# A change to a kernel

A Trainium2 kernel in raw Bass. Each change is traced through the code before it is run; then its result is given, and at the end why.

## The inputs

From the reference program:

~~~python
kernel_name = 'mk_seq_postln_d1_jaxref_r4_fa05a4'
~~~

The reference program's inputs, by name, type and shape:

~~~text
L0_attn_x: float32 [8, 1024, 256]
L0_attn_Wq: float32 [256, 256]
L0_attn_bq: float32 [256]
L0_attn_Wk: float32 [256, 256]
L0_attn_bk: float32 [256]
L0_attn_Wv: float32 [256, 256]
L0_attn_bv: float32 [256]
L0_attn_Wo: float32 [256, 256]
L0_attn_bo: float32 [256]
L0_ffn_router_w0: float32 [256, 32]
L0_ffn_wg0: float32 [32, 256, 128]
L0_ffn_wu0: float32 [32, 256, 128]
L0_ffn_wd0: float32 [32, 128, 256]
L0_ffn_router_w1: float32 [256, 32]
L0_ffn_wg1: float32 [32, 256, 128]
L0_ffn_wu1: float32 [32, 256, 128]
L0_ffn_wd1: float32 [32, 128, 256]
~~~

## The kernel

This version passes the check below. Parts that the changes do not touch are left out, as marked.

~~~python
import numpy as np
import math
import concourse.bass as bass
from concourse import mybir
from contextlib import ExitStack
F32, BF16, I32, U32 = mybir.dt.float32, mybir.dt.bfloat16, mybir.dt.int32, mybir.dt.uint32
F32R = mybir.dt.float32r
ALU, ACT, AX = mybir.AluOpType, mybir.ActivationFunctionType, mybir.AxisListType
P = 128
L, D, H, DH = 1024, 256, 16, 16
DC = D // P
G = 4
HALF = 512
KC = L // P
# ... lines 15 to 33 left out
NE, HID, NG, TOPK = 32, 128, 2, 2
RSQRT_SEED = 0x5F3759DF
def n_tiles(tokens):
    return (tokens * TOPK + NE * (P - 1)) // P
def n_early(tokens):
    return -(-((tokens - L) * TOPK - NE * (P - 1)) // P)
def n_covered(b):
    return ((b + 1) * L * TOPK + NE * (P - 1)) // P
def const_layout(nb):
    at, out = 0, {}
    for name, width in (("ident", P), ("iota", max(n_tiles(nb * L), nb * NE)), ("scan", KC), ("pid", 1), ("spots", TOPK)):
# ... lines 45 to 48 left out
WCHUNK = 8
# ... lines 50 to 55 left out
def schedule(nb):
    b_jobs, a_jobs = {}, {}
    put = lambda jobs, t, *job: jobs.setdefault(t, []).append(job)
    for b in range(nb):
        start, end = SPB * b, SPB * (b + 1)
        for u in range(UPB):
            put(b_jobs, start + STEPS * u - 4, "M", UPB * b + u)
        for c, at in enumerate((start - 56, start - 33 if b else start - 24)):
            for q in range(QUARTERS):
                put(b_jobs, at + q, "Q", b, c, q)
                put(b_jobs, at + QUARTERS + q, "K", b, c, q)
        for i in range(KC):
            put(b_jobs, start - 7 + i, "V", b, i)
        if b == nb - 1:
            continue
        at = chain_at(nb, b)
        for i in range(KC):
            put(a_jobs, at["O"] + i, "O", b, i)
        for i in range(KC // 2):
            put(b_jobs, at["T"] + i // at["rate"], "T", b, i)
            put(a_jobs, at["L"] + i // at["rate"], "L", b, i)
        put(a_jobs, at["R"], "R", b)
    put(a_jobs, chain_at(nb, nb - 2)["E"], "E")
# ... lines 79 to 82 left out
        at = dict(O=22, norm=23, scale=39, T=48, L=50, x1=48, top2=57, exp=67, route=73, choose=74, marks=75, R=78, ranks=79,
                  rank_sums=80, choices=86)
        rate = 1
    else:
        at = dict(O=22, norm=23, scale=38, T=40, L=41, x1=40, top2=43, exp=45, route=46, choose=46, marks=47, R=48, ranks=49,
                  rank_sums=50, choices=52, table=53, E=55)
        rate = 2
    return dict({name: end + t for name, t in at.items()}, rate=rate)
def list_at(nb, b, t):
    if b < nb - 3:
        return SPB * (b + 2) + (27 if t < KC - 2 else 38) + LISTS * t, 1
    if b == nb - 3:
        return SPB * (b + 2) + 26 + LISTS * t // 2, 2
    return SPB * (b + 1) + 54 + t, 2
# ... lines 97 to 103 stand in the diff
QUARTER = L // QUARTERS
HEADS, LONE_HEADS = (0, 2, 1, 3), (0, 1, 2, 3)
MAX_STEPS, NORM_STEPS, TOP_STEPS, ROUTE_STEPS, RANK_STEPS = 2, 2 * KC + 13, 2 * KC * NG + 2, 8, 11
SPLIT_STEPS = 8
SPILL_STEPS = 5
LAST_RANK_STEPS = 13
NXG, NXT, NY, NBK = 10, 3, 6, 4
# ... lines 111 to 113 left out
FIRST_AT, LAST_AT, ADD_LAG = 9, 7, 4
AHEAD = 8
NGU, HT_LAG, DOWN_LAG = 3, 2, 3
# ... lines 117 to 123 left out
def scatter_rows(pool, source, g, kk, index, dram):
    return pool.indirect_dma_start(dram["rows"][g], bass.IndirectOffsetOnAxis(ap=index, axis=0), source, None)
def program(nc, nb, dram, cols, width):
# ... lines 127 to 135 left out
    NT = n_tiles(tokens)
    N = NG * NT
# ... lines 138 to 155 left out
    with ExitStack() as ctx:
        ps = lambda name, shape: ctx.enter_context(nc.psum_tensor(name, shape, F32))
        sem = lambda name: ctx.enter_context(nc.semaphore(name))
# ... lines 159 to 168 left out
        keep = {
            "rank": sb("rank", [P, TOPK, NG, 2 * KC]),
            "expert": sb("expert", [P, TOPK, NG, 2 * KC]),
            "listed": sb("listed", [P, TOPK, NG, 2 * KC], I32),
# ... lines 173 to 175 left out
            "tag": sb("tag", [P, TOPK, nb * KC, TAG]),
        }
        early_row = sb("early_row", [2, P], I32)
        WGU, WD, WE = NE * DC * 2 * HID, D, NE // WCHUNK
        w0_at = kept.at
        w1_at = w0_at + 4 * (WGU + (NE + WE) * WD) + 576
# ... lines 182 to 185 left out
        w_q, w_k, w_v = (sb(n, [P, DC, D]) for n in ("w_q", "w_k", "w_v"))
# ... lines 187 to 260 left out
        s_par, s_xt, s_y = sem("parameters_in"), sem("x_t_in"), sem("y_in")
        s_set, s_ones = sem("constants_made"), sem("ones_made")
        s_bfill, s_bdrain = sem("b_filled"), sem("b_drained")
        s_afill, s_adrain = sem("a_filled"), sem("a_drained")
        s_pv, s_ocp = sem("pv_done"), sem("o_copied")
        s_den = sem("den_moved")
        s_oraw = sem("o_raw_out")
        s_swap, s_parts = sem("swapped_in"), sem("parts_out")
        s_pool, s_mask = sem("pool_step"), sem("upper_parts_made")
        s_stack = [sem(f"stack_in{i}") for i in range(NSTK)]
        s_mrow = sem("max_rows_in")
        s_max, s_recip, s_norm = sem("max_parts_made"), sem("reciprocals_made"), sem("norm_step")
        s_scaled = sem("rows_scaled")
        s_top, s_route, s_rank = sem("top2_step"), sem("route_step"), sem("rank_step")
        s_x1 = sem("x1_out")
        s_eexp = sem("router_exp")
        s_blank, s_spill = sem("blank_out"), sem("spill_step")
        s_stage, s_marked = [sem(f"stage_in{i}") for i in range(2)], sem("stage_marked")
        s_list = [sem(f"rows_listed{i}") for i in range(2)]
        s_table, s_owner = sem("table_step"), sem("owners_made")
# ... lines 281 to 284 left out
        con = lambda name: consts[:, cols[name][0]:cols[name][0] + cols[name][1]]
# ... lines 286 to 313 left out
        def rotate(eng, b, c, which):
# ... lines 315 to 319 left out
            eng.tensor_tensor(f[:, :], f[:, :], trig[:, 0, :], ALU.mult).then_inc(s_pool, 1)
            eng.tensor_tensor(swapped, swapped, trig[:, 1, :], ALU.mult).then_inc(s_pool, 1)
# ... lines 322 to 343 left out
        def norm_o(eng, b):
# ... lines 345 to 347 left out
            for c in range(DC):
                o = o_feat[b % 2][:, c, :]
                eng.tensor_tensor(o, o, o_den[:, c, :], ALU.mult).then_inc(s_pool, 1)
                eng.wait_ge(s_pool, at + 2 * c + 1)
                eng.tensor_scalar(o, o, bias[:, 2, c:c + 1], None, ALU.add).then_inc(s_pool, 1)
        def choose(pool, b):
# ... lines 354 to 362 left out
            pool.tensor_scalar(weight(0), by(denom[:, :]), 0.5, None, ALU.mult).then_inc(s_route, 1)
            for kk in range(TOPK):
                pool.tensor_copy(keep["expert"][:, kk, :, half], by(top_idx[:, :, kk])).then_inc(s_route, 1)
            pool.wait_ge(s_route, at + 5)
            pool.tensor_tensor(weight(1), by(exps[:, n * NE:]), weight(0), ALU.mult).then_inc(s_route, 1)
        def rank_sums(pool, b):
# ... lines 369 to 375 left out
            pool.tensor_tensor(get(totals[:, :]), get(totals[:, :]),
                              keep["counts"][:, b, :, :].unsqueeze(3).to_broadcast([P, NG, NE, KC]), ALU.add).then_inc(s_rank, 1)
# ... lines 378 to 383 left out
            pool.tensor_tensor(ii, rr, hot[0][:, :, :, :], ALU.mult).then_inc(s_rank, 1)
            pool.wait_ge(s_rank, at + 7)
            pool.tensor_tensor(rr, rr, hot[1][:, :, :, :], ALU.mult).then_inc(s_rank, 1)
# ... lines 387 to 397 left out
        def spread_inverse(eng, b, heads):
# ... lines 399 to 401 left out
            for h in heads:
                lo = h % (P // DH) * DH
                eng.dma_start(o_den[lo:lo + DH, h * DH // P, :],
                              dram["inv"][b, h:h + 1, :].to_broadcast([DH, L])).then_inc(s_den, 16)
# ... lines 406 to 417 left out
        def attention_sync(sp):
# ... lines 419 to 478 left out
            def blank(i):
# ... lines 480 to 483 left out
                if at == 0:
                    spill = dram["rows"][g][NE * region(nb):, :].rearrange("(e r) w -> r e w", e=2)
                    sp.dma_start(spill[0:P], blank_row[:, :].unsqueeze(1).to_broadcast([P, 2, ROW])).then_inc(s_blank, 16)
# ... lines 487 to 565 left out
        def attention_gpsimd(pool):
# ... lines 567 to 579 left out
            for _, name, args in pool_order:
# ... lines 581 to 598 left out
                elif name == "list":
# ... lines 600 to 606 left out
                    pool.tensor_copy(rows[:, :, D:ROW], keep["tag"][:, :, m, :]).then_inc(s_marked, 1)
                    pool.wait_ge(s_marked, m + 1)
                    step, rate = list_at(nb, b, t)
                    for n, (g, kk) in enumerate((g, kk) for g in range(NG if b < nb - 2 else 1) for kk in range(TOPK)):
                        pool.wait_ge(s_pv, min(step - 1 + n // rate, n_steps))
                        scatter_rows(pool, rows[:, kk, :], g, kk, listed[:, kk, g, at:at + 1], dram).then_inc(s_list[t % 2], 16)
        def attention_scalar(act):
# ... lines 614 to 628 left out
            def values(b, i):
# ... lines 630 to 632 left out
                act.activation(v_sb[b % 2][:, i * H * VW:(i + 1) * H * VW].rearrange("p (h d) -> p h d", d=VW)[:, :, 0:DH],
                               src[:, 0:D].rearrange("p (h d) -> p h d", d=DH), ACT.Copy).then_inc(s_bdrain, 1)
# ... lines 635 to 647 left out
            for t in range(first, steps_end):
                if t == k_step(0, 0) + 1:
                    first_stack()
                for k in range(2):
                    if 0 <= t < n_steps:
                        for j in heads_of(t)[2 * k:2 * k + 2]:
# ... lines 654 to 656 left out
                            act.activation(probs[t % NPR][:, j, :], src[:, :], ACT.Exp,
                                           scale=float(DH) ** -0.5).then_inc(s_bdrain, 1)
# ... lines 659 to 685 left out
        def attention_tensor(pe):
# ... lines 687 to 728 left out
            def maxima_rows(u):
# ... lines 730 to 733 left out
                pe.transpose(out[0:G * KC * NPART, 0:P], max_parts[:, :, :, :].rearrange("p s i n -> p (s i n)"),
                             con("ident")).then_inc(s_bfill, 1)
# ... lines 736 to 758 left out
            def early_owners():
                out = a_tile()
                pe.wait_ge(s_owner, 1)
                pe.transpose(out[0:2, 0, 0:P], early_owner[:, :], con("ident")).then_inc(s_afill, 1)
# ... lines 763 to 800 left out
            for t in range(first, steps_end):
                if t == 0:
                    pe.wait_ge(s_set, NSET)
# ... lines 804 to 835 left out
        def attention_vector(vec):
# ... lines 837 to 841 left out
            def add_heads(b, i):
                src = arrived()
                vec.wait_ge(s_pool, pool_no[("bias_y", (b,))] + 1)
                vec.tensor_tensor(y[:, i, :], src[:, 0, 0:D], y[:, i, :], ALU.add).then_inc(s_adrain, 1)
# ... lines 846 to 875 left out
            def norm(b):
# ... lines 877 to 888 left out
                vec.scalar_tensor_tensor(shift[:, :], mean_var[:, :, 0], -1.0, rstd[:, :], ALU.mult, ALU.mult).then_inc(s_norm, 1)
                yield 1
            def top2(b):
# ... lines 892 to 901 left out
                vec.tensor_tensor(shifted[:, 0:n * NE].rearrange("p (a e) -> p a e", e=NE), logits[:, :, :],
                                  top_val[:, :, 0:1].to_broadcast([P, n, NE]), ALU.subtract).then_inc(s_top, 1)
# ... lines 904 to 915 left out
            def marks(b):
                half = slice(b % 2 * KC, (b % 2 + 1) * KC)
                vec.wait_ge(s_route, ROUTE_STEPS * b + 6)
                for kk in range(TOPK):
                    vec.tensor_tensor(hot[kk][:, :, :, :],
                                      con("iota")[:, 0:NE].unsqueeze(1).unsqueeze(1).to_broadcast([P, NG, KC, NE]),
                                      keep["expert"][:, kk, :, half].unsqueeze(3).to_broadcast([P, NG, KC, NE]),
                                      ALU.is_equal).then_inc(s_route, 1)
                    yield 6
            def ranks(b):
# ... lines 926 to 928 left out
                vec.tensor_tensor_scan(incl[:, :], scan_bf[:, :], totals[:, :], 0.0, ALU.mult, ALU.add).then_inc(s_rank, 1)
# ... lines 930 to 934 left out
            def ranks_of_choices(b):
# ... lines 936 to 940 left out
                vec.tensor_reduce(keep["rank"][:, 0, :, half], ii, AX.X, ALU.add).then_inc(s_rank, 1)
                yield 6
                vec.tensor_reduce(keep["rank"][:, 1, :, half], rr, AX.X, ALU.add).then_inc(s_rank, 1)
# ... lines 944 to 948 left out
                vec.scalar_tensor_tensor(listed[:, :, :, half], keep["expert"][:, :, :, half], float(region(nb)),
                                         keep["rank"][:, :, :, half], ALU.mult, ALU.add).then_inc(s_rank, 1)
# ... lines 951 to 961 left out
            chores.append((chain_at(nb, nb - 2)["table"], 7, early_table()))
            def between(t):
# ... lines 964 to 966 left out
                elif t >= SPB * (nb - 1):
                    room = 4
                elif "O" in held:
# ... lines 970 to 972 left out
                while True:
# ... lines 974 to 976 left out
                    chore = min(ready, key=lambda x: (x[1] != 0, x[0]))
                    cost = next(chore[2], None)
                    if cost is None:
                        chores.remove(chore)
                    else:
# ... lines 982 to 993 stand in the diff
                upper(vec, 0, 0, which)
            for which in range(2):
                lower(vec, 0, 0, which)
            for t in range(first, steps_end):
                ta = t + LEAD
# ... lines 999 to 1006 left out
                for name, *args in a_jobs.get(t, []):
                    if name == "O":
                        add_heads(*args)
                    elif name == "L":
                        take_logits(*args)
                    elif name == "R":
# ... lines 1013 to 1024 left out
        y_rows = [sb(f"y_rows{i}", [P, D]) for i in range(NY)]
        back = [sb(f"back{i}", [P, TOPK, ROW]) for i in range(NBK)]
        more = Region(o_feat_at, o_feat_at + 16 * L)
        back += [more.tensor(f"back{i}", [P, TOPK, ROW]) for i in range(NBK, 2 * NBK)]
        spare = sb("spare", [P, 2, NG, P])
        owner_row = [sb(f"owner_row{g}", [4, P], I32) for g in range(NG)]
        stats2, mean_var2 = sb("stats2", [P, 2, KC, 6]), sb("mean_var2", [P, 2, KC, 2])
        rstd2, half_var2, newton2, shift2 = (sb(n, [P, 2, KC]) for n in ("rstd2", "half_var2", "newton2", "shift2"))
        spot = [sb(f"spot{i}", [P, 1], I32) for i in range(NSP)]
        weights0, weights1 = Region(w0_at, w1_at), Region(w1_at, t_at)
        w_gu = [weights0.tensor("w_gu0", [P, WGU]), weights1.tensor("w_gu1", [P, WGU])]
        w_d = weights0.tensor("w_d", [P, (NE + WE) * WD])
# ... lines 1037 to 1043 stand in the diff
        cuts_in = [cut_room.tensor(f"cuts_in{h}", [P, P]) for h in range(2)]
        spare_at = cut_room.tensor("spare_at", [P, 2])
        def table_room(room, S, halves):
            return dict(whole=room("whole", [P, S], I32), bounds=room("bounds", [P, NE + S]), ones=room("table_ones", [P, S]),
                        width=room("width", [P, S]), ends=room("ends", [P, S]), off=room("off", [P, S]),
                        below=room("below", [P, halves, S]), picked=room("picked", [P, halves, S]),
# ... lines 1050 to 1058 left out
        def owner_table(vec, g, early):
# ... lines 1060 to 1066 left out
            each = lambda x, n: x.unsqueeze(1).to_broadcast([P, halves, n])
            of_tile = lambda x, n: x.unsqueeze(2).to_broadcast([P, halves, n])
# ... lines 1069 to 1078 left out
            if g == 0:
                step(vec.tensor_scalar(whole[:, 0:NE], keep["counts"][:, nb - 1, 0, :], float(P), float(-P), ALU.max, ALU.add))
                if not early:
                    step(vec.tensor_scalar(whole[:, NE:S], keep["counts"][:, nb, 0, :], float(P), -1.0, ALU.max, ALU.add))
            else:
                step(vec.tensor_scalar(whole.rearrange("p (b e) -> p b e", e=NE), keep["counts"][:, 1:nb + 1, 1, :], float(P + 1), -1.0,
# ... lines 1085 to 1092 left out
            step(vec.tensor_tensor_scan(ends, ones_s, width, 0.0, ALU.mult, ALU.add))
# ... lines 1094 to 1096 left out
            for h in range(halves):
                step(vec.tensor_scalar(ids[:, h:h + 1], con("pid"), float(h * P), None, ALU.add))
# ... lines 1099 to 1103 left out
            step(vec.tensor_scalar(seg, seg, float(S - 1), None, ALU.min))
            yield
            step(vec.tensor_tensor(below, each(con("iota")[:, 0:S], S), of_tile(seg, S), ALU.is_equal))
            yield
            step(vec.tensor_tensor(picked, below, each(off, S), ALU.mult))
# ... lines 1109 to 1117 left out
            step(vec.tensor_tensor(part, mine, each(con("iota")[:, 0:NE], NE), ALU.mult))
# ... lines 1119 to 1123 left out
            step(vec.tensor_scalar(first, first, float(P), float(2 * P), ALU.mult, ALU.add))
            yield
            if not early:
                step(vec.tensor_tensor(part, mine, each(keep["counts"][:, nb, g, :], NE), ALU.mult))
# ... lines 1128 to 1130 left out
                step(vec.tensor_tensor(part, mine, each(keep["spill"][:, g, :], NE), ALU.mult))
# ... lines 1132 to 1136 left out
                step(vec.scalar_tensor_tensor(moved, held, float(region(nb)), moved, ALU.is_gt, ALU.mult))
# ... lines 1138 to 1142 left out
            step(vec.scalar_tensor_tensor(row, expert, float(region(nb)), first, ALU.mult, ALU.add))
            yield
            vec.tensor_scalar(row, row, float(-P), None, ALU.add).then_inc(s_owner if early else s_cuts, 1)
# ... lines 1146 to 1151 left out
        for job, slot in ([(("O", i), O_AT + i) for i in range(KC)] + [(("T", i), T_AT + i) for i in range(KC // 2)]
                          + [(("L", i), L_AT + i) for i in range(KC // 2)] + [(("R", i), R_AT + i) for i in range(2)]
                          + [((name, g), OWNER_AT[g] + i) for g in range(NG) for i, name in ((0, "W"), (2, "C"))]):
            assert slot not in c_jobs and slot >= max(c_jobs, default=0)
            c_no[job] = len(c_no)
# ... lines 1157 to 1165 stand in the diff
        assert all(use_no[0, t] < use_no[1, t] for t in range(TT))
        in_ring = [n for n, (_, which, t) in enumerate(uses) if not (which and t >= TT - KC)]
        place_of = {n: i for i, n in enumerate(in_ring)}
        added = lambda n: sum(TOPK if which else 1 for _, which, _ in uses[:n + 1])
        s_use = [sem(f"ring_in{i}") for i in range(len(ring))]
        s_end = [sem(f"end_in{i}") for i in range(KC)]
        use_full = {}
        full = [0] * len(ring)
        for n in in_ring:
            full[place_of[n] % len(ring)] += 16
            use_full[n] = full[place_of[n] % len(ring)]
        s_w0, s_d0 = sem("w_gu0_in"), sem("w_d0_in")
        s_w1, s_d1 = [sem(f"w_gu1_in{c}") for c in range(WCHUNK)], [sem(f"w_d1_in{c}") for c in range(WCHUNK)]
        s_cuts = sem("cuts_step")
        s_x = [sem(f"x_rows_in{i}") for i in range(NXG)]
        s_tx, s_xc = sem("x_transposed"), sem("x_cols_made")
        s_gu, s_silu, s_hid = sem("gate_up_done"), sem("gate_made"), sem("hidden_made")
        s_ht, s_htc, s_down, s_yr = sem("hidden_transposed"), sem("hidden_t_made"), sem("down_done"), sem("y_rows_made")
        s_placed = [sem(f"y_placed{i}") for i in range(NY)]
        s_again, s_remarked = [sem(f"stage_again{i}") for i in range(2 * NBK)], sem("stage_remarked")
        s_listed = [sem(f"stage_listed{i}") for i in range(2 * NBK)]
        s_cfill, s_cdrain = sem("chain_filled"), sem("chain_drained")
        s_add, s_norm2, s_stat = sem("row_added"), sem("norm2_step"), sem("row_statistics")
        s_scales, s_fin, s_out = sem("scales_ready"), sem("normalised"), sem("out_written")
        SLOTS = out_at(nb - 1) + 1
        HT_FROM = NT + FIRST_AT
        last_order = [*range(NBK, KC), *range(NBK)]
        relist = [(1, nb - 2, t) for t in range(KC)] + [(g, nb - 1, t) for g in range(NG) for t in last_order]
        staged_at = [t if b == nb - 1 else t % NBK for _, b, t in relist]
# ... lines 1195 to 1200 left out
        def load_gate_up(sp, g, c):
            w = WE * DC * 2 * HID
            sp.dma_start(w_gu[g][:, c * w:(c + 1) * w],
                         dram[f"w_gu{g}"][:, c * WE:(c + 1) * WE].rearrange("p e c s h -> p (e c s h)")).then_inc(s_w1[c] if g else s_w0, 16)
        def load_down(sp, g, c):
# ... lines 1206 to 1211 stand in the diff
            for i in range(NY):
                placed(eng, n - i)
        def list_used(eng, m):
            eng.wait_ge(s_listed[staged_at[m]], 16 * TOPK * use_of_place[m])
        def all_listed(eng, n):
            for m in range(max(0, n - KC), n):
                list_used(eng, m)
        def owner_at(n):
            if n < EARLY:
                return early_row, 0, 1, n
            g, i = divmod(n, NT)
            return owner_row[g], i // P, 2 + i // P, i % P
        def owners_known(eng, n):
            if n == 0:
                eng.wait_ge(s_adrain, na_all)
            elif n == EARLY:
                eng.wait_ge(s_cdrain, c_no["W", 0] + 1)
            elif n == NT:
                eng.wait_ge(s_cdrain, c_no["W", 1] + 1)
        def load_rows(sp, n):
            g = n // NT
# ... lines 1233 to 1237 left out
            elif n == 2:
                attention_over(sp)
            elif n == EARLY:
                all_listed(sp, 2 * KC)
            elif n == NT:
                all_listed(sp, 3 * KC)
            if n >= NXG:
                if n - NXG < NT:
# ... lines 1246 to 1252 left out
        def finish_sync(sp):
            def load_stage(m):
                g, b, t = relist[m]
                n, i = b * KC + t, staged_at[m]
                if use_of_place[m] > 1:
                    sp.wait_ge(s_listed[i], 16 * TOPK * (use_of_place[m] - 1))
                sp.dma_start(back[i][:, :, 0:D], dram["x1"][n * P:(n + 1) * P, :].unsqueeze(1).to_broadcast([P, TOPK, D])
# ... lines 1260 to 1285 left out
            def weights():
                for i, c in enumerate((0, 1, 4, 5, 6, 7, 2, 3)):
                    yield W1_AT + 6 * i
                    if i == 0:
                        sp.wait_ge(s_cdrain, len(c_no))
                        load_down(sp, 1, 0)
                    if c == 2:
# ... lines 1293 to 1302 stand in the diff
                    if n == 0:
                        sp.wait_ge(s_gu, NT)
                        stored(sp, NT - 1)
                    if which == 0:
                        rows = dram["y"][0]
                    else:
                        rows = dram["y"][1]
                        if t % KC == 0:
                            stored(sp, NT + n_covered(t // KC) - 1)
                    rows = rows[t * P * TOPK:(t + 1) * P * TOPK, :].rearrange("(p k) d -> p k d", k=TOPK)
                    if n in place_of:
                        r = place_of[n] % len(ring)
                        if place_of[n] >= len(ring):
                            sp.wait_ge(s_add, added(in_ring[place_of[n] - len(ring)]))
                        sp.dma_start(ring[r], rows).then_inc(s_use[r], 16)
                    else:
                        if t % KC == 0:
                            sp.wait_ge(s_gu, N)
                        sp.dma_start(at_end[t % KC], rows).then_inc(s_end[t % KC], 16)
            def written():
# ... lines 1323 to 1329 stand in the diff
                if n < N:
                    load_rows(sp, n)
                for run in going:
                    run(n - AHEAD)
            sp.wait_ge(s_out, 16 * nb)
        def finish_gpsimd(pool):
            def place_y(n):
                pool.wait_ge(s_yr, n + 1)
                pool.indirect_dma_start(dram["y"][n // NT],
                                        bass.IndirectOffsetOnAxis(ap=spot[n % NSP][:, :], axis=0),
                                        y_rows[n % NY][:, :], None).then_inc(s_placed[n % NY], 16)
            def mark(m):
# ... lines 1342 to 1344 left out
                pool.tensor_copy(back[i][:, :, D:ROW], keep["tag"][:, :, n, :]).then_inc(s_remarked, 1)
            def scatter(m, kk):
                g, b, t = relist[m]
                half, i = b % 2 * KC + t, staged_at[m]
                scatter_rows(pool, back[i][:, kk, :], g, kk, listed[:, kk, g, half:half + 1], dram).then_inc(s_listed[i], 16)
# ... lines 1350 to 1379 left out
        def finish_scalar(act):
# ... lines 1381 to 1393 left out
            def rows_out(m):
                act.wait_ge(s_down, m + 1)
                if m == NT:
                    act.wait_ge(s_yr, NT)
                if m >= NY:
                    placed(act, m - NY)
                act.activation(y_rows[m % NY][:, :], y_bank(m)[:, 0:D], ACT.Copy).then_inc(s_yr, 1)
# ... lines 1401 to 1437 left out
            for n in range(SLOTS):
# ... lines 1439 to 1443 left out
                if NT <= n - DOWN_LAG < N:
                    rows_out(n - DOWN_LAG)
# ... lines 1446 to 1449 left out
        def finish_tensor(pe):
            b = nb - 1
            def transpose_x(n):
# ... lines 1453 to 1457 left out
                for dc in range(DC):
                    ins = pe.transpose(ps_x[n % 2][:, dc, :], x_rows[n % NXG][:, dc * P:(dc + 1) * P], con("ident"))
                ins.then_inc(s_tx, 1)
            def gate_up(n, e):
                g, i = divmod(n, NT)
                if n == 0:
                    pe.wait_ge(s_w0, 16 * WCHUNK)
                elif g == 1 and i < NE and i % WE == 0:
                    pe.wait_ge(s_w1[i // WE], 16)
# ... lines 1467 to 1474 left out
            def transpose_h(n):
                pe.wait_ge(s_hid, n + 1)
                if n > 0:
                    pe.wait_ge(s_htc, n)
                pe.transpose(ps_h[:, 0:P], hidden[n % NGU][:, :], con("ident")).then_inc(s_ht, 1)
            def down(n, e):
# ... lines 1481 to 1486 stand in the diff
                if n == TWO_Y + 1:
                    pe.wait_ge(s_cdrain, len(c_no))
                elif n > 0:
                    pe.wait_ge(s_yr, n if n <= TWO_Y else n - 1)
                pe.matmul(y_bank(n)[:, 0:D], hidden_t[n % 2][:, :], w_d[:, bass.ds(e * D + down_at(g), D)],
                          start=True, stop=True).then_inc(s_down, 1)
            def project_out(i):
                pe.wait_ge(s_norm2, 2 * DC)
                for c in range(DC):
                    ins = pe.matmul(ps_id[:, 0:D], o_feat[b % 2][:, c, i * P:(i + 1) * P], w_o[:, c, :],
                                    start=c == 0, stop=c == DC - 1)
                ins.then_inc(s_cfill, 1)
            def transpose_x1(i):
                pe.wait_ge(s_scaled, KC * b + 2 * (i + 1))
                for a in range(2):
                    for dc in range(DC):
                        at = (a * DC + dc) * P
                        ins = pe.transpose(ps_id[:, at:at + P], y[:, 2 * i + a, dc * P:(dc + 1) * P], con("ident"))
# ... lines 1505 to 1511 left out
            def count(i):
                pe.wait_ge(s_route, ROUTE_STEPS * nb)
                for kk in range(TOPK):
                    ins = pe.matmul(ps_id[:, :], (ones_bf, tri_bf)[i][:, :], hot[kk][:, :, :, :].rearrange("p g t e -> p (g t e)"),
                                    start=kk == 0, stop=kk == TOPK - 1)
                ins.then_inc(s_cfill, 1)
            def owners(g):
                pe.wait_ge(s_cuts, 3 * g + 1)
                pe.transpose(ps_id[0:4, 0:P], owner_of[g][:, :, :].rearrange("p w h -> p (w h)"), con("ident")).then_inc(s_cfill, 1)
# ... lines 1521 to 1525 left out
            def chain(n):
# ... lines 1527 to 1531 left out
                elif name == "T":
                    transpose_x1(i)
                elif name == "L":
                    route(i)
                elif name == "R":
                    count(i)
                elif name == "W":
# ... lines 1539 to 1549 left out
            for n in range(N + DOWN_LAG):
# ... lines 1551 to 1556 left out
                if 0 <= n - DOWN_LAG:
                    down(n - DOWN_LAG, expert.pop(n - DOWN_LAG))
# ... lines 1559 to 1562 left out
        def finish_vector(vec):
# ... lines 1564 to 1569 left out
            def drains():
                for i in range(KC):
# ... lines 1572 to 1575 left out
                    vec.tensor_tensor(y[:, i, :], ps_id[:, 0:D], y[:, i, :], ALU.add).then_inc(s_cdrain, 1)
# ... lines 1577 to 1588 left out
                for g in range(NG):
# ... lines 1590 to 1596 left out
                    vec.scalar_tensor_tensor(to, ps_id[:, 0:2 * P].rearrange("p (h n) -> p h n", h=2), con("pid"), to,
                                             ALU.is_gt, ALU.mult).then_inc(s_cdrain, 1)
            def chain():
# ... lines 1600 to 1605 left out
                for c in range(DC):
                    o = o_feat[b % 2][:, c, :]
                    vec.tensor_tensor(o, o, o_den[:, c, :], ALU.mult).then_inc(s_norm2, 1)
# ... lines 1609 to 1627 left out
                vec.scalar_tensor_tensor(shift[:, :], mean_var[:, :, 0], -1.0, rstd[:, :], ALU.mult, ALU.mult).then_inc(s_norm, 1)
# ... lines 1629 to 1636 left out
                vec.tensor_tensor(shifted[:, 0:n_log * NE].rearrange("p (a e) -> p a e", e=NE), logits[:, :, :],
                                  top_val[:, :, 0:1].to_broadcast([P, n_log, NE]), ALU.subtract).then_inc(s_top, 1)
# ... lines 1639 to 1666 left out
                vec.tensor_tensor_scan(incl[:, :], scan_bf[:, :], totals[:, :], 0.0,
                                       ALU.mult, ALU.add).then_inc(s_rank, 1)
# ... lines 1669 to 1672 left out
                vec.tensor_tensor(get(totals[:, :]), get(totals[:, :]),
                                  keep["counts"][:, b, :, :].unsqueeze(3).to_broadcast([P, NG, NE, KC]), ALU.add).then_inc(s_rank, 1)
# ... lines 1675 to 1682 left out
                vec.scalar_tensor_tensor(move[:, :, :], keep["counts"][:, nb, :, :], float(region(nb)), number, ALU.is_gt,
                                         ALU.mult).then_inc(s_spill, 1)
# ... lines 1685 to 1687 left out
                vec.tensor_tensor(move[:, :, :], number, spilling[:, :].unsqueeze(2).to_broadcast([P, NG, NE]), ALU.is_equal).then_inc(s_spill, 1)
                vec.wait_ge(s_spill, 3)
                vec.tensor_scalar(move[:, :, :], move[:, :, :], float(SPILL), float((NE + 1) * region(nb) - home(nb)), ALU.mult, ALU.add).then_inc(s_spill, 1)
                vec.wait_ge(s_spill, 4)
                vec.scalar_tensor_tensor(move[:, :, :], number, float(-region(nb)), move[:, :, :], ALU.mult, ALU.add).then_inc(s_spill, 1)
# ... lines 1693 to 1695 left out
                vec.tensor_scalar(far, rr, float(region(nb)), None, ALU.is_ge).then_inc(s_rank, 1)
                vec.wait_ge(s_rank, at + 6)
                vec.tensor_tensor(far, far, keep["spill"][:, :, :].unsqueeze(2).to_broadcast([P, NG, KC, NE]),
                                  ALU.mult).then_inc(s_rank, 1)
# ... lines 1700 to 1703 left out
                vec.tensor_tensor(ii, rr, hot[0][:, :, :, :], ALU.mult).then_inc(s_rank, 1)
                yield R_AT + 6
                vec.wait_ge(s_rank, at + 9)
                vec.tensor_tensor(rr, rr, hot[1][:, :, :, :], ALU.mult).then_inc(s_rank, 1)
                vec.tensor_reduce(keep["rank"][:, 0, :, half], ii, AX.X, ALU.add).then_inc(s_rank, 1)
                yield R_AT + 7
                vec.wait_ge(s_rank, at + 10)
                vec.tensor_reduce(keep["rank"][:, 1, :, half], rr, AX.X, ALU.add).then_inc(s_rank, 1)
# ... lines 1712 to 1714 left out
                vec.scalar_tensor_tensor(listed[:, :, :, half], keep["expert"][:, :, :, half], float(region(nb)),
                                         keep["rank"][:, :, :, half], ALU.mult, ALU.add).then_inc(s_rank, 1)
# ... lines 1717 to 1719 left out
                for g in range(NG):
# ... lines 1721 to 1727 left out
                    for h in range(2):
                        vec.tensor_scalar(cuts_in[h][:, :], con("ident"), again_of[g][:, h:h + 1], None, ALU.mult).then_inc(s_cuts, 1)
                        vec.tensor_scalar(spare_at[:, h:h + 1], con("pid"), float(tokens * TOPK + h * P * P), None, ALU.add).then_inc(s_table, 1)
                    table_steps[0] += 2
                    vec.wait_ge(s_table, table_steps[0])
                    for h in range(2):
                        vec.tensor_scalar(spare[:, h, g, :], con("iota")[:, 0:P], float(P), spare_at[:, h:h + 1],
                                          ALU.mult, ALU.add).then_inc(s_table, 1)
                    table_steps[0] += 2
            def tile_work(n):
                if n < N:
# ... lines 1739 to 1752 left out
                    vec.scalar_tensor_tensor(hidden[n % NGU][:, :], gate[n % NGU][:, :], tag[:, 1 + g:2 + g],
                                             ps_g[n % NGU][:, HID:2 * HID], ALU.mult, ALU.mult).then_inc(s_hid, 1)
# ... lines 1755 to 1760 left out
                if 0 <= n - DOWN_LAG < NT:
# ... lines 1762 to 1765 left out
                    vec.scalar_tensor_tensor(y_rows[m % NY][:, :], x_rows[m % NXG][:, 0:D], 1.0 / TOPK, y_bank(m)[:, 0:D],
                                             ALU.mult, ALU.add).then_inc(s_yr, 1)
            def combined():
                for n, (slot, which, t) in enumerate(uses):
# ... lines 1770 to 1781 left out
                    for kk in range(TOPK):
                        if kk:
                            vec.wait_ge(s_add, added(n) - TOPK + kk)
                        vec.tensor_tensor(acc[:, t, :], rows[:, kk, :], acc[:, t, :], ALU.add).then_inc(s_add, 1)
                    vec.wait_ge(s_add, added(n))
                    vec.bn_stats(stats2[:, t // KC % 2, t % KC, :], acc[:, t, :]).then_inc(s_stat, 1)
            def scales():
                for b in range(nb):
# ... lines 1790 to 1805 left out
                    vec.scalar_tensor_tensor(shift[:, :], mean_var[:, :, 0], -1.0, rstd[:, :], ALU.mult, ALU.mult).then_inc(s_scales, 1)
# ... lines 1807 to 1834 left out
def inverse_root(vec, s_done, at, var, rstd, half_var, scratch):
# ... lines 1836 to 1841 left out
    vec.tensor_scalar(rstd[:, :].bitcast(I32), rstd[:, :].bitcast(I32), -1.0, float(RSQRT_SEED), ALU.mult, ALU.add).then_inc(s_done, 1)
    yield 1
    for i in range(3):
        vec.wait_ge(s_done, at + 3 + 3 * i)
        vec.tensor_tensor(scratch[:, :], rstd[:, :], rstd[:, :], ALU.mult).then_inc(s_done, 1)
        yield 1
        vec.wait_ge(s_done, at + 4 + 3 * i)
        vec.scalar_tensor_tensor(scratch[:, :], scratch[:, :], -0.5, half_var[:, :], ALU.mult, ALU.mult).then_inc(s_done, 1)
        yield 1
        vec.wait_ge(s_done, at + 5 + 3 * i)
        vec.scalar_tensor_tensor(rstd[:, :], scratch[:, :], 1.5, rstd[:, :], ALU.add, ALU.mult).then_inc(s_done, 1)
        yield 1
def tables(nb):
    cols, width = const_layout(nb)
    out = np.zeros((P, width), np.float32)
    trig = np.zeros((P, 2, L), np.float32)
    put = lambda name, v: out.__setitem__((slice(None), slice(cols[name][0], cols[name][0] + cols[name][1])), v)
    inv_freq = (np.float32(1.0) / np.float32(10000.0) ** (np.arange(0, DH, 2, dtype=np.float32) / np.float32(DH))).astype(np.float32)
    angle = (np.arange(L, dtype=np.float32)[:, None] * inv_freq[None, :]).astype(np.float32).T
    dim = np.arange(P) // (P // DH)
    trig[:, 0] = np.cos(angle)[dim % (DH // 2)]
    trig[:, 1] = (np.sin(angle)[dim % (DH // 2)] * np.where(dim < DH // 2, np.float32(-1), np.float32(1))[:, None])
    put("ident", np.eye(P, dtype=np.float32))
# ... lines 1865 to 1871 stand in the diff
    by_dim = np.arange(D).reshape(DC, P // DH, DH).transpose(0, 2, 1).reshape(D)
    chunks = lambda w: np.ascontiguousarray(w.reshape(DC, P, -1).transpose(1, 0, 2))
    out = {
        "x_t": np.ascontiguousarray(x.transpose(0, 2, 1).reshape(nb, DC, P, L).transpose(0, 2, 1, 3)),
        "x": np.ascontiguousarray(x.reshape(nb, KC, P, D).transpose(0, 2, 1, 3)),
        "w_q": chunks(inp["attn_Wq"].T[:, by_dim]),
# ... lines 1878 to 1880 left out
        "bias": np.ascontiguousarray(np.stack([inp["attn_bq"][by_dim], inp["attn_bk"][by_dim], inp["attn_bv"]])
                                     .reshape(3, DC, P).transpose(2, 0, 1)),
        "bo_row": np.ascontiguousarray(np.broadcast_to(inp["attn_bo"][None, :], (P, D))),
        "router": chunks(np.concatenate([inp["ffn_router_w0"], inp["ffn_router_w1"]], axis=1)),
    }
    out["consts"], out["trig"] = tables(nb)
    out["tri"] = np.triu(np.ones((P, P), np.float32), 1)
    by_chunk = lambda w: w.reshape(NE, DC, P, HID).transpose(2, 0, 1, 3)
    for g in range(NG):
        out[f"w_gu{g}"] = np.ascontiguousarray(np.stack([by_chunk(inp[f"ffn_wg{g}"]), by_chunk(inp[f"ffn_wu{g}"])], axis=3))
        out[f"w_d{g}"] = np.ascontiguousarray(inp[f"ffn_wd{g}"].transpose(1, 0, 2))
    return out
def build(nc, nb, a):
    tokens = nb * L
    cols, width = const_layout(nb)
    dram = dict(a)
# ... lines 1897 to 1899 left out
    dram["x1"] = nc.dram_tensor("x1_dram", [tokens, D], F32, kind="Internal").ap()
    dram["rows"] = [nc.dram_tensor(f"rows_dram{g}", [list_rows(nb), ROW], F32, kind="Internal").ap() for g in range(NG)]
    dram["y"] = [nc.dram_tensor(f"y_dram{g}", [tokens * TOPK + n_tiles(tokens) * P, D], F32, kind="Internal").ap() for g in range(NG)]
    program(nc, nb, dram, cols, width)
def kernel(**inputs):
    import concourse.bacc as bacc
    from concourse.bass_utils import run_bass_kernel_spmd
    arrays = host_arrays({name[3:]: np.asarray(v) for name, v in inputs.items()}, 8)
    nb = arrays["x"].shape[0]
# ... lines 1909 to 1911 left out
    args["out"] = nc.dram_tensor("out", (nb, L, D), F32, kind="ExternalOutput").ap()
    build(nc, nb, args)
    return run_bass_kernel_spmd(nc, [arrays], core_ids=[0]).results[0]["out"]
~~~

## The check

Each version is built for the chip and then run in the instruction-level simulator with its race detector on. The run must end, and the outputs must be finite and agree with the reference within bounds. A version can fail by a data race, a semaphore race, a deadlock, NaN or inf, wrong values, a read of memory that it has not written, or a refusal by the build. The simulator fills memory that was never written with NaN and refuses most reads of bytes that still belong to an earlier tile. The race detector takes semaphore waits and drains, with what follows from them, as order. Queue order serves between TensorE's matmuls and transposes, except in the row-tile case below; on another engine it does not order a compute instruction's write after an earlier compute instruction's read, whatever the distance. It also counts as data races, when nothing orders them, two engines on one PSUM bank and 32-partition quadrant, reads included; two matmuls from different row tiles of one tiling mode into one bank and quadrant; and two Pool instructions in which different Q7 cores both read or both write the same 16 partitions, the cores being counted from each operand's start partition. A wait on an engine's compute instruction covers its earlier compute instructions. Most reads of SBUF or PSUM bytes last written under another tensor's name are refused, padding included.

## Change 1, to the kernel above

~~~diff
--- before.py
+++ after.py
@@ -97,7 +97,7 @@
 BLANK = 4
 TAG = 1 + 2
 ROW = D + TAG
-NSET = 5
+NSET = 7
 SPILL = 3 * P
 LISTS = NG * TOPK
 QUARTERS = 4
@@ -982,12 +982,17 @@
                         room -= cost
             vec.wait_ge(s_par, 16 * 7)
             vec.memset(keep["counts"][:, 0, :, :], float(P)).then_inc(s_set, 1)
+            by_batch = [keep["tag"][:, kk, :, 0].rearrange("p (b t) -> p b t", t=KC) for kk in range(TOPK)]
             for kk in range(TOPK):
-                vec.tensor_scalar(keep["tag"][:, kk, :, 0], con("iota")[:, 0:nb * KC], float(TOPK * P), con("spots")[:, kk:kk + 1],
-                                  ALU.mult, ALU.add).then_inc(s_set, 1)
+                vec.tensor_scalar(by_batch[kk], con("iota")[:, 0:nb].unsqueeze(2).to_broadcast([P, nb, KC]), float(TOPK * L),
+                                  con("spots")[:, kk:kk + 1], ALU.mult, ALU.add).then_inc(s_set, 1)
             vec.tensor_copy(tri_bf[:, :], tri).then_inc(s_set, 1)
             vec.tensor_copy(scan_bf[:, :].rearrange("p (n t) -> p n t", t=KC),
                             con("scan").unsqueeze(1).to_broadcast([P, NG * NE, KC])).then_inc(s_set, 1)
+            vec.wait_ge(s_set, NSET - TOPK)
+            for kk in range(TOPK):
+                vec.scalar_tensor_tensor(by_batch[kk], con("iota")[:, 0:KC].unsqueeze(1).to_broadcast([P, nb, KC]), float(TOPK * P // KC),
+                                         by_batch[kk], ALU.mult, ALU.add).then_inc(s_set, 1)
             vec.wait_ge(s_set, NSET)
             for which in range(2):
                 rotate(vec, 0, 0, which)
@@ -1037,7 +1042,7 @@
         down_at = lambda g: (WE if g == 0 else 0) * WD
         acc = w_gu[0][:, :].rearrange("p (t d) -> p t d", d=D)
         pair_of = lambda x: x.rearrange("p (k d) -> p k d", k=TOPK)
-        ring = [b[:, :, 0:D] for b in back[0:NBK]] + [pair_of(w_d[:, (NE * WD + i * TOPK * D):(NE * WD + (i + 1) * TOPK * D)]) for i in range(2)]
+        ring = [pair_of(b[:, :, :].rearrange("p k w -> p (k w)")[:, 0:TOPK * D]) for b in back[0:NBK]] + [pair_of(w_d[:, (NE * WD + i * TOPK * D):(NE * WD + (i + 1) * TOPK * D)]) for i in range(2)]
         at_end = [pair_of(w_gu[1][:, i * TOPK * D:(i + 1) * TOPK * D]) for i in range(KC)]
         cut_room = Region(w1_at, w1_at + 16 * L)
         ones = cut_room.tensor("ones", [P, P])
@@ -1157,9 +1162,10 @@
             c_jobs[slot] = job
         assert OWNER_AT[0] + 2 < EARLY - NXG
         uses = []
+        ALONE = n_covered(0) + LAST_AT - FIRST_AT
         for t in range(TT):
             b, i = divmod(t, KC)
-            uses.append((NT + FIRST_AT + 2 * t, 0, t))
+            uses.append((NT + FIRST_AT + (t if t < ALONE else 2 * t - ALONE), 0, t))
             uses.append((NT + n_covered(b) + LAST_AT + (2 if b < nb - 2 else 1) * i, 1, t))
         uses.sort()
         use_no = {(which, t): n for n, (_, which, t) in enumerate(uses)}
@@ -1206,6 +1212,9 @@
             at = down_at(g) + c * WE * WD
             sp.dma_start(w_d[:, at:at + WE * WD],
                          dram[f"w_d{g}"][:, c * WE:(c + 1) * WE].rearrange("p e d -> p (e d)")).then_inc(s_d1[c] if g else s_d0, 16)
+        def load_expert_down(sp, e):
+            at = down_at(1) + e * WD
+            sp.dma_start(w_d[:, at:at + WD], dram["w_d1"][:, e]).then_inc(s_d1[e // WE], 16)
         def placed(eng, n):
             eng.wait_ge(s_placed[n % NY], 16 * (n // NY + 1))
         def stored(eng, n):
@@ -1293,10 +1302,13 @@
                         all_listed(sp, 3 * KC - NBK)
                     load_gate_up(sp, 1, c)
                 for c in range(1, WCHUNK):
-                    yield NT + DOWN_LAG + c
+                    yield NT + DOWN_LAG - 2 + c
                     if c == 1:
                         sp.wait_ge(s_down, NT)
-                    load_down(sp, 1, c)
+                        for j in range(WE):
+                            load_expert_down(sp, WE + j)
+                    else:
+                        load_down(sp, 1, c)
             def combined():
                 for n, (slot, which, t) in enumerate(uses):
                     yield slot
@@ -1323,7 +1335,7 @@
                 for b in range(nb):
                     yield out_at(b)
                     sp.wait_ge(s_fin, KC * (b + 1))
-                    sp.dma_start(dram["out"][b].rearrange("(t p) d -> p t d", p=P),
+                    sp.dma_start(dram["out"][b].rearrange("(p t) d -> p t d", p=P),
                                  acc[:, b * KC:(b + 1) * KC, :]).then_inc(s_out, 16)
             going = [paced(x()) for x in (chain, stages, weights, combined, written)]
             for n in range(2, SLOTS + AHEAD):
@@ -1481,6 +1493,8 @@
                 g, i = divmod(n, NT)
                 if n == 0:
                     pe.wait_ge(s_d0, 16 * WCHUNK)
+                elif g == 1 and i // WE == 1:
+                    pe.wait_ge(s_d1[1], 16 * (i - WE + 1))
                 elif g == 1 and i < NE and i % WE == 0:
                     pe.wait_ge(s_d1[i // WE], 16)
                 pe.wait_ge(s_htc, n + 1)
@@ -1865,7 +1879,8 @@
     put("iota", np.arange(cols["iota"][1], dtype=np.float32)[None, :])
     put("scan", (np.arange(KC) != 0).astype(np.float32)[None, :])
     put("pid", np.arange(P, dtype=np.float32)[:, None])
-    put("spots", (np.arange(P)[:, None] * TOPK + np.arange(TOPK)[None, :]).astype(np.float32))
+    put("spots", (np.arange(P)[:, None] % KC * (P * TOPK) + np.arange(P)[:, None] // KC * TOPK
+                  + np.arange(TOPK)[None, :]).astype(np.float32))
     return out, trig
 def host_arrays(inp, nb):
     x = np.ascontiguousarray(inp["attn_x"][:nb])
~~~

### Trace

1. Hunks in order.
 - `NSET` goes from 5 to 7.
 - Vector set-up: `keep["tag"][:, kk, :, 0]` is made by a multiply-add, then by a second in-place pass; touches `s_set`, `iota`, `spots`.
 - `ring`: the first four places become the first 512 contiguous columns of `back[0..3]`.
 - `uses`: slots of the `which == 0` reads change, by `ALONE`.
 - New `load_expert_down`: one DMA per expert into `w_d`, adding 16 to `s_d1[e // WE]`.
 - `weights()`: the down chunks start two slots earlier, and chunk 1 becomes four DMAs.
 - `written()`: `out` is viewed as `(p t) d`.
 - PE `down`: a new wait on `s_d1[1]` for i = 4..7.
 - `tables`: a new `spots`.

2. `s_set` count. The printed increments are memset 1, tensor_scalar 2, `tri_bf` 1 and `scan_bf` 1, so 5; the two `scalar_tensor_tensor` make 7. `NSET - TOPK` = 5 is met only when the first five have finished, so the in-place pass reads finished bytes. All are Vector increments. `pe.wait_ge(s_set, NSET)` follows the constant. This closes.

3. Are the new operands legal? `by_batch[kk]` is a [P, 8, 8] view with partition in dim 0. `iota[:, 0:nb]` broadcast over KC, and `iota[:, 0:KC]` broadcast over nb, have the same shape, and iota is at least nb*NE = 256 wide. The scalar 32.0 is an immediate. The tensors are F32 in SBUF over all 128 partitions. Legal.

4. Do the tag values and the new output layout agree? tag = 2048*b + 32*t + (p % 8)*256 + (p // 8)*2 + kk. Halved, the position within the batch is (p % 8)*128 + 16*t + p // 8. Token n = 128*t + p gives n % 8 = p % 8 and n // 8 = 16*t + p // 8. First: t=0, p=0 gives 0. Middle: t=3, p=77 gives 5*128 + 48 + 9 = 697, where n = 461 = 8*57 + 5 and 5*128 + 57 = 697. Last: t=7, p=127 gives 7*128 + 112 + 15 = 1023. So tile t' = n % 8, partition p' = n // 8, and `(p t) d` writes row 8*p' + t' = n. Values stay below 2^24. Correct, and the permutation stays inside a batch, which is the granularity at which `stored(sp, NT + n_covered(t // KC) - 1)` waits.

5. Ring view. `back[i]` is [P, 2, ROW] with ROW = 259, so 518 contiguous columns, of which 512 are used; `pair_of` gives [P, 2, 256]. Do the newly covered columns 256..258 still hold a tag that a scatter needs? `load_rows` at n == NT runs `all_listed(sp, 3 * KC)`, covering relist entries 16..23, the final uses of stage places 0..7. The first ring DMA has slot NT + 9, run at SP iteration NT + 17, on the same sequencer after that wait. The scatters have landed, and each follows the Pool tag copy. Reads are of the same bytes and the same tensor. Closes.

6. Slots of `uses`. n_covered(0) = (2048 + 4064)//128 = 47, so ALONE = 47 + 7 - 9 = 45. For `which` 0: t=0 at NT+9, t=44 at NT+53, t=45 at NT+54, t=63 at NT+90. For `which` 1: t=0 at NT+54, t=47 at NT+148, t=63 at NT+173. Each t has its 0-use before its 1-use, so the assert holds. `added`, `use_full` and `place_of` are computed from the sorted list. The first use is still (0, 0), so `sp.wait_ge(s_gu, NT)` and `stored(sp, NT - 1)` still precede everything. Does the quicker pace block SP? Place r is reused after six uses whose slots are no later, and SP has issued row loads eight slots ahead, so Vector can reach those adds. No cycle in the printed lines; the Vector body 1770-1781 is left out.

7. Earlier down loads. Chunk 1 is at slot NT + 3 - 2 + 1 = NT + 2, run at SP iteration NT + 10 after `load_rows(NT + 10)`. `sp.wait_ge(s_down, NT)` needs PE `down(NT - 1)`, at PE iteration NT + 2, whose rows are already requested. No cycle. Experts 4..7 of group 1 go to columns 1024..2047, formerly group 0's first chunk (`down_at(0)` = 1024); `s_down >= NT` covers those reads. The destination is inside `w_d`, and source and destination are both [128, 256].

8. Completion of the four DMAs. `for j in range(WE): load_expert_down(sp, WE + j)` issues experts 4, 5, 6, 7 back to back with no wait between them. All four do `.then_inc(s_d1[e // WE], 16)` with e // 4 = 1, so one semaphore runs from 0 to 64.

9. Consumer: `elif g == 1 and i // WE == 1: pe.wait_ge(s_d1[1], 16 * (i - WE + 1))`. i=4 waits 16, i=5 waits 32, i=6 waits 48, i=7 waits 64. Then `down` reads one expert's 256 columns. Does 16 mean that expert 4 has landed? The 16 is a sum of per-engine increments. The Trainium skill's DMA page says that engines finish independently, that DMAs are not ordered by sharing a queue, and that when two DMAs in flight share a semaphore a wait on 16·(k+1) can pass before DMA k has landed, since the later one's engines fill the count.

10. Test for something that rescues it. 12 increments of expert 4 and 4 of expert 5 satisfy 16, and nothing printed between the wait and the matmul orders the other four shares of expert 4. The same holds at 32 and 48; only 64 requires all four DMAs. `pe.wait_ge(s_htc, n + 1)` concerns the hidden tile, not the load. Before the change `s_d1[1]` got one DMA and a wait of 16, which was unambiguous. The untouched `s_d0` has eight DMAs but waits for the total, `16 * WCHUNK`. So the wait at i = 4 can be met by different increments: a semaphore race, with a possible read of unlanded weights behind it.

11. The remaining arms: i // WE == 1 takes i = 4, which the old branch took before; chunks 2..7 still wait 16 for one DMA each. Later tiles i >= NE rely on PE having passed 64 at i = 7. Fine.

12. Weighing. The tag arithmetic, output view, ring view and slot order hold. The fault is the partial waits 16, 32, 48 on `s_d1[1]` with four unordered DMAs in flight. It is a property of the code on any schedule and does not need late data. The stale matmul read is its consequence, so the forecast is a semaphore race, first met at tile 4 of group 1.

Verdict before the run: it fails with a semaphore race (chance of passing: 12 in 100).

### Result

The version failed with a semaphore race.

~~~text
SemaphoreRace: PE (I-39070) waits for semaphore $164 w_d1_in1 >= 16, which can be met by SP (I-4237) (incremented it to 16) and also by SP (I-4240) (incremented it to 64): on hardware the wait may pass after either.
~~~

## Trying a fix

Steps 8 to 10 found it: $164 is s_d1[1], PE I-39070 is the wait for 16 at i = 4, and SP I-4237 and I-4240 are the first and fourth of the four expert loads, which bring it to 16 and 64. Each expert needs a semaphore that no other load raises.

~~~diff
--- before.py
+++ after.py
@@ -1183,4 +1183,5 @@
         s_w0, s_d0 = sem("w_gu0_in"), sem("w_d0_in")
         s_w1, s_d1 = [sem(f"w_gu1_in{c}") for c in range(WCHUNK)], [sem(f"w_d1_in{c}") for c in range(WCHUNK)]
+        s_e1 = [s_d1[1]] + [sem(f"w_d1_expert{j}") for j in range(1, WE)]
         s_cuts = sem("cuts_step")
         s_x = [sem(f"x_rows_in{i}") for i in range(NXG)]
@@ -1215,5 +1216,5 @@
         def load_expert_down(sp, e):
             at = down_at(1) + e * WD
-            sp.dma_start(w_d[:, at:at + WD], dram["w_d1"][:, e]).then_inc(s_d1[e // WE], 16)
+            sp.dma_start(w_d[:, at:at + WD], dram["w_d1"][:, e]).then_inc(s_e1[e - WE], 16)
         def placed(eng, n):
             eng.wait_ge(s_placed[n % NY], 16 * (n // NY + 1))
@@ -1495,5 +1496,5 @@
                     pe.wait_ge(s_d0, 16 * WCHUNK)
                 elif g == 1 and i // WE == 1:
-                    pe.wait_ge(s_d1[1], 16 * (i - WE + 1))
+                    pe.wait_ge(s_e1[i - WE], 16)
                 elif g == 1 and i < NE and i % WE == 0:
                     pe.wait_ge(s_d1[i // WE], 16)
~~~

Experts 4 to 7 each get one load, one semaphore and one wait for 16, so another expert's load cannot satisfy the wait. PE passes all four before any tile i >= NE. The loads still follow s_down >= NT. Three semaphores are added; the number $164 and the printed later declarations make a total under 256 likely. The earlier slots and the closer pace of the uses could still show a hidden fault in left-out Vector lines, so a pass is likely but not certain. Chance of passing: 82 in 100.

The patched version passed the check.

The pass confirms that one semaphore and one wait of 16 for each of experts 4 to 7 close the race, and that the three added semaphores fit. The patch cures the fault and gives up neither the per-expert loads nor the separate wait for each expert; it costs three semaphores. The set-up, ring, slot and output hunks passed only together, so none is proven alone, and the patched version was not run on a chip.

## Why change 1 failed

The rule that decides the case is on the Trainium skill's DMA page: a DMA's 16 is the sum of increments from engines that finish independently, so two DMAs in flight on one semaphore can fill each other's count. Before the change one DMA stood behind `s_d1[1]`, and its wait of 16 was the total.

A chip would be harmed too: by that page the matmul could read weights of `w_d` that have not landed. That is not run.

The trace in hindsight. Steps 8 to 10 decided it, and they hold. The recounts hold too: five set-up increments before the wait on `NSET - TOPK`, position 697 for token 461, `ALONE` = 45, and expert columns 1024 to 2047.

The patched version keeps the tag, output, ring and slot edits, so the doubts closed in steps 2 to 7 are settled for the check by its pass. Step 6 left the Vector body unseen ("1770-1781 is left out"), so its no-cycle finding rested partly on unprinted lines.

To carry over. When several DMAs raise one semaphore, check whether any wait counts less than the total. Such a wait is safe if each increment that it leaves out is ordered after the wait, or after the increments that it counts. Otherwise give the transfers separate semaphores, wait for the total, or issue the later transfer only after a wait for the earlier one's full count.
